# A change to a kernel

A Trainium2 kernel in Tile for eight cores. Each change is traced through the code before it is run; then its result is given, and at the end why.

## The kernel

This version passes the check below.

~~~python
import concourse.bass as bass
import concourse.tile as tile
from concourse import mybir
AF = mybir.ActivationFunctionType
ALU = mybir.AluOpType
BF = mybir.dt.bfloat16
FH = mybir.dt.float16
F32 = mybir.dt.float32
PSUM = bass.MemoryType.PSUM
ALLC = ("core_a", "core_b", "hbm")
CHUNKS = [256, 256]
L = 512
NE = 4
def input_shard_spec():
    return {
        "L0_attn_x": (("core_b", "hbm"), None, None),
        "L0_attn_dt_proj_w": ("core_a", None),
        "L0_attn_dt_proj_b": ("core_a",),
        "L0_attn_A_log": ("core_a", None),
        "L0_attn_D": ("core_a",),
        "L0_ffn_w1": (ALLC, None, None),
        "L0_ffn_b1": (ALLC, None),
        "L0_ffn_w2": (ALLC, None, None),
        "L0_ffn_ln_g": (ALLC, None),
        "L0_ffn_ln_b": (ALLC, None),
    }
def col(ap):
    return ap.unsqueeze(1)
def kernel(tc, ins, outs):
    nc = tc.nc
    out = outs[0]
    I = {k.replace("L0_attn_", "").replace("L0_ffn_", ""): v for k, v in ins.items()}
    V, S, G, P, Y = nc.vector, nc.scalar, nc.gpsimd, nc.tensor, nc.sync
    offs = [sum(CHUNKS[:i]) for i in range(len(CHUNKS))]
    NCH = len(CHUNKS)
    with tc.tile_pool(name="w", bufs=1) as w, \
            tc.tile_pool(name="k", bufs=2) as kp, \
            tc.tile_pool(name="ps", bufs=1, space=PSUM) as pp, \
            tc.manual_schedule():
        def psA(shape, dt=F32):
            return pp.tile(shape, dt, name="pa", tag="a", bufs=3)
        def psM(shape, dt=F32):
            return pp.tile(shape, dt, name="pm", tag="m", bufs=3)
        def psB(shape, dt=F32):
            return pp.tile(shape, dt, name="pb", tag="b", bufs=1)
        def sb(shape, dt, name):
            return w.tile(shape, dt, name=name)
        idb = sb([128, 128], BF, "idb")
        V.memset(idb[:], 1.0)
        wrm = sb([128, 512], BF, "wrm")
        V.memset(wrm[:], 0.0)
        xt = sb([128, 4, 128], BF, "xt")
        xsrc = I["x"][0].rearrange("(t p) d -> p t d", p=128)
        win = sb([128, 4, 128], BF, "win")
        cw = sb([128, 2, 4], BF, "cw")
        cb = sb([128, 2], BF, "cb")
        gb = sb([128, 2], BF, "gb")
        Al = sb([128, 16], BF, "Al")
        tD = sb([128, 2], BF, "tD")
        dtw = sb([128, 8], BF, "dtw")
        xpH = sb([128, 2, 256], BF, "xpH")
        xpD = sb([8, 256], BF, "xpD")
        w1n = sb([128, 4, 128], BF, "w1n")
        w2n = sb([128, 512], BF, "w2n")
        s3 = sb([128, 6], BF, "s3")
        opn = sb([128, 256], BF, "opn")
        cn = sb([8, 128], BF, "cn")
        b2r = sb([1, 1024], BF, "b2r")
        Y.dma_start(xt[:, 0:2], xsrc[:, 0:2])
        S.dma_start(xt[:, 2:4], xsrc[:, 2:4])
        G.dma_start(cw[:], I["conv_w"].rearrange("(h p) k -> p h k", p=128))
        S.preload_act_table_set("natural_log_exp_and_others")
        Y.dma_start(win[:], I["in_proj_w"].rearrange("(t p) d -> p t d", p=128))
        S.dma_start(gb[:, 0:1], col(I["ln_gamma"][:]))
        S.dma_start(gb[:, 1:2], col(I["ln_beta"][:]))
        Y.dma_start(Al[:], I["A_log"][:, :])
        G.affine_select(idb[:], idb[:], pattern=[[-1, 128]], compare_op=ALU.is_equal, fill=0.0, base=0,
                        channel_multiplier=1)
        Y.dma_start(xpH[:, 0, :], I["x_proj_w"][8:24, :].unsqueeze(0).to_broadcast([8, 16, 256]))
        Y.dma_start(xpH[:, 1, :], I["x_proj_w"][24:40, :].unsqueeze(0).to_broadcast([8, 16, 256]))
        Y.dma_start(dtw[:], I["dt_proj_w"][:, :])
        Y.dma_start(xpD[:], I["x_proj_w"][0:8, :])
        Y.dma_start(cb[:], I["conv_b"].rearrange("(h p) -> p h", p=128))
        Y.dma_start(tD[:, 0:1], col(I["dt_proj_b"][:]))
        Y.dma_start(tD[:, 1:2], col(I["D"][:]))
        Y.dma_start(w1n[:], I["w1"][0].rearrange("(t p) d -> p t d", p=128))
        Y.dma_start(w2n[:], I["w2"][0])
        Y.dma_start(s3[:, 0:1], col(I["ln_g"][0]))
        Y.dma_start(s3[:, 1:2], col(I["ln_b"][0]))
        Y.dma_start(s3[:, 2:6], I["b1"][0].rearrange("(t p) -> p t", p=128))
        Y.dma_start(opn[:], I["out_proj_w"][:, :])
        Y.dma_start(cn[:], I["centroids"][:, :])
        Y.dma_start(b2r[:], I["b2"][:, :].rearrange("e d -> (e d)").unsqueeze(0))
        hv = V.partition_id() // 4
        hp = P.partition_id() // 4
        eps = sb([128, 2], F32, "eps")
        V.memset(eps[:, 0:1], 1e-5)
        V.memset(eps[:, 1:2], 1e-10)
        idh = sb([128, 128], FH, "idh")
        V.tensor_copy(idh[:], idb[:])
        Z = sb([128, 248], FH, "Z")
        V.memset(Z[:], 0.0)
        V.memset(Z[:, 120:128], 1.0)
        G.affine_select(Z[:, 120:128], Z[:, 120:128], pattern=[[-16, 8]], compare_op=ALU.is_ge, fill=0.0, base=0,
                        channel_multiplier=1)
        G.affine_select(Z[:, 120:128], Z[:, 120:128], pattern=[[16, 8]], compare_op=ALU.is_ge, fill=0.0, base=15,
                        channel_multiplier=-1)
        ones1 = sb([1, 128], BF, "ones1")
        V.memset(ones1[:], 1.0)
        hT = sb([128, L + 3], FH, "hT")
        V.memset(hT[:, 0:3], 0.0)
        yr = [sb([128, 8, c // 8], FH, f"yr{i}") for i, c in enumerate(CHUNKS)]
        fall = [sb([c // 2, 8, 128], BF, f"fall{i}") for i, c in enumerate(CHUNKS)]
        rr = [sb([128, 8, c // 8], FH, f"rr{i}") for i, c in enumerate(CHUNKS)]
        Wall = sb([128, 8, 1028], BF, "Wall")
        with tc.collective(replica_groups=[list(range(8))],
                           shared_outs=[Wall[:]] + [t[:] for t in rr] + [t[:] for t in yr] + [t[:] for t in fall],
                           sems=1 + 3 * NCH) as cc:
            def send(i, dst, src, **kw):
                n = cc.remote_dma_broadcast_einops(dst, src, remote_sem=cc.sems[i], **kw)
                cc.wait_inc(cc.sems[i], n, acquire=[dst])
            def warm(n):
                pw = psB([128, 512])
                for _ in range(n):
                    P.matmul(pw[:], lhsT=wrm[:, 0:128], rhs=wrm[:], start=True, stop=True)
            warm(8)
            dg = sb([128, 2, 4, 128], BF, "dg")
            Wk = sb([128, 2, 4, 128], FH, "Wk")
            for hh in range(2):
                G.tensor_tensor(dg[:, hh], idb[:].unsqueeze(1).to_broadcast([128, 4, 128]),
                                cw[:, hh].unsqueeze(2).to_broadcast([128, 4, 128]), ALU.mult)
            st = sb([128, 4, 6], F32, "st")
            mv = sb([128, 4, 2], F32, "mv")
            for t in range(4):
                V.bn_stats(st[:, t, :], xt[:, t, :])
                V.bn_aggr(mv[:, t, :], st[:, t, :])
            lv = sb([128, 2, 4], F32, "lv")
            rs = sb([128, 2, 4], F32, "rs")
            Ae = sb([128, 16], F32, "Ae")
            S.activation(Ae[:], Al[:], AF.Exp)
            S.activation(lv[:, 0, :], mv[:, :, 1], AF.Ln, bias=eps[:, 1:2], scale=1.0 + 1e-5)
            S.activation(lv[:, 1, :], mv[:, :, 1], AF.Ln, bias=eps[:, 0:1])
            S.activation(rs[:], lv[:], AF.Exp, scale=-0.5)
            S.preload_act_table_set("silu_and_others")
            gbf = sb([128, 2], F32, "gbf")
            V.tensor_copy(gbf[:], gb[:])
            Ab = sb([128, 16], BF, "Ab")
            V.tensor_scalar(Ab[:], Ae[:], -1.0, None, ALU.mult)
            wzn = sb([128, 128], BF, "wzn")
            V.tensor_copy(wzn[:], win[:, bass.ds(hv + 2, 1), :].rearrange("p a b -> p (a b)"))
            hk = sb([128, 4, 128], FH, "hk")
            for t in range(4):
                V.tensor_scalar(hk[:, t, :], xt[:, t, :], mv[:, t, 0:1], rs[:, 0, t:t + 1], ALU.subtract, ALU.mult)
            pk = []
            for hh in range(2):
                pk.append(psM([128, 512]))
                P.matmul(pk[hh][:], lhsT=win[:, hh, :], rhs=dg[:, hh].rearrange("p a b -> p (a b)"), start=True, stop=True)
            pz = psM([128, 128], BF)
            P.transpose(pz[:], wzn[:], idb[:])
            pT = psA([128, 512], FH)
            for t in range(4):
                P.transpose(pT[:, t * 128:(t + 1) * 128], hk[:, t, :], idh[:])
            wz = sb([128, 128], BF, "wz")
            S.activation(wz[:], pz[:], AF.Copy)
            S.activation(Wk[:, 0].rearrange("p a b -> p (a b)"), pk[0][:], AF.Copy)
            V.tensor_scalar(hT[:, 3:], pT[:], gbf[:, 0:1], gbf[:, 1:2], ALU.mult, ALU.add)
            V.tensor_copy(Wk[:, 1].rearrange("p a b -> p (a b)"), pk[1][:])
            warm(2)
            cbf = sb([128, 2], F32, "cbf")
            V.tensor_copy(cbf[:], cb[:])
            xc = sb([128, 2, L], FH, "xc")
            zs = sb([128, L], FH, "zs")
            pzz = psA([128, L])
            P.matmul(pzz[:], lhsT=wz[:], rhs=hT[:, 3:], start=True, stop=True)
            S.activation(zs[:], pzz[:], AF.Silu)
            for hh in range(2):
                px = psA([128, L])
                for k in range(4):
                    P.matmul(px[:], lhsT=Wk[:, hh, k, :], rhs=hT[:, k:k + L], start=(k == 0), stop=(k == 3))
                S.activation(xc[:, hh, :], px[:], AF.Silu, bias=cbf[:, hh:hh + 1])
            S.preload_act_table_set("softplus")
            selA = sb([128, 16, 8, 16], BF, "selA")
            selE = sb([128, NE, 8, 16], FH, "selE")
            if NE:
                G.tensor_copy(selE[:].rearrange("p g j s -> p (g j) s"),
                              idb[:, 0:8 * NE].unsqueeze(2).to_broadcast([128, 8 * NE, 16]))
            for q in range(4):
                G.tensor_tensor(selA[:, 4 * q:4 * q + 4].rearrange("p g j s -> p (g j) s"),
                                idb[:, 32 * q:32 * q + 32].unsqueeze(2).to_broadcast([128, 32, 16]),
                                Ab[:].unsqueeze(1).to_broadcast([128, 32, 16]), ALU.mult)
            tDf = sb([128, 2], F32, "tDf")
            V.tensor_copy(tDf[:], tD[:])
            dD = sb([128, 128], FH, "dD")
            V.tensor_scalar(dD[:], idh[:], tDf[:, 1:2], 1.0 / 64, ALU.mult, ALU.mult)
            pd = psM([8, 128], BF)
            P.transpose(pd[:], dtw[:], idb[:])
            dtwT = sb([8, 128], BF, "dtwT")
            V.tensor_copy(dtwT[:], pd[:])
            px4 = psM([128, 4, 128], BF)
            for k in range(2):
                for hh in range(2):
                    P.transpose(px4[:, k * 2 + hh, :], xpH[:, k, hh * 128:hh * 128 + 128], idb[:])
            xpT = sb([128, 4, 128], BF, "xpT")
            V.tensor_copy(xpT[:], px4[:])
            pw = psM([128, 2, 128])
            for hh in range(2):
                P.matmul(pw[:, hh, :], lhsT=xpD[:, hh * 128:hh * 128 + 128], rhs=dtwT[:], start=True, stop=True)
            Wdt = sb([128, 2, 128], FH, "Wdt")
            V.tensor_copy(Wdt[:], pw[:])
            rk = sb([128, 4, 128], FH, "rk")
            for t in range(4):
                V.tensor_scalar(rk[:, t, :], xt[:, t, :], mv[:, t, 0:1], rs[:, 1, t:t + 1], ALU.subtract, ALU.mult)
            V.tensor_tensor(rk[:], rk[:], xt[:], ALU.add)
            pdt = psM([128, L])
            pB = psA([128, L])
            pC = psA([128, L])
            for hh in range(2):
                P.matmul(pdt[:], lhsT=Wdt[:, hh, :], rhs=xc[:, hh, :], start=(hh == 0), stop=(hh == 1))
            for k, pbc in ((0, pB), (1, pC)):
                for hh in range(2):
                    P.matmul(pbc[:], lhsT=xpT[:, 2 * k + hh, :], rhs=xc[:, hh, :], start=(hh == 0), stop=(hh == 1))
            Bs = sb([128, L], FH, "Bs")
            Cs = sb([128, L], FH, "Cs")
            sp = sb([128, L], F32, "sp")
            dth = sb([128, 2, L], BF, "dth")
            du = sb([128, L], FH, "du")
            V.tensor_scalar(Bs[:], pB[:], 0.125, None, ALU.mult)
            V.tensor_copy(Cs[:], pC[:])
            for c in range(NCH):
                sl = slice(offs[c], offs[c] + CHUNKS[c])
                S.activation(sp[:, sl], pdt[:, sl], AF.Softplus, bias=tDf[:, 0:1])
                V.scalar_tensor_tensor(du[:, sl], sp[:, sl], 0.125,
                                       xc[:, bass.ds(hv, 1), sl].rearrange("p a b -> p (a b)"), ALU.mult, ALU.mult)
                V.tensor_copy(dth[:, 0, sl], sp[:, sl])
                V.tensor_tensor(dth[:, 1, sl], sp[:, sl], dth[:, 0, sl], ALU.subtract)
            S.preload_act_table_set("natural_log_exp_and_others")
            dub = sb([128, 16, L], FH, "dub")
            for c in range(NCH):
                c0, n = offs[c], CHUNKS[c]
                for g in range(NE if c == 0 else 0, 16):
                    Y.dma_start(dub[:, g, c0:c0 + n],
                                du[8 * g:8 * g + 8, c0:c0 + n].unsqueeze(1).to_broadcast([8, 16, n]))
            pr = psM([128, 512], FH)
            for t in range(4):
                P.transpose(pr[:, t * 128:(t + 1) * 128], rk[:, t, :], idh[:])
            rT = sb([128, 512], FH, "rT")
            def prep_r():
                S.activation(rT[:], pr[:], AF.Copy)
                for c in range(NCH):
                    c0, n = offs[c], CHUNKS[c]
                    send(1 + 2 * NCH + c, rr[c][:], rT[:, c0:c0 + n].rearrange("p (s f) -> p s f", s=8),
                         rearrange="R p S f -> S p R f")
            s3f = sb([128, 6], F32, "s3f")
            pay = sb([128, 1028], BF, "pay")
            w1T = sb([128, 512], BF, "w1T")
            def prep_w1():
                p1 = psM([128, 512], BF)
                for t in range(4):
                    P.transpose(p1[:, t * 128:(t + 1) * 128], w1n[:, t, :], idb[:])
                G.tensor_copy(s3f[:], s3[:])
                S.activation(w1T[:], p1[:], AF.Copy)
                S.activation(pay[:, 0:512], p1[:], AF.Copy, scale=s3f[:, 0:1])
            def prep_w2():
                p2 = psM([128, 512], BF)
                for t in range(4):
                    P.transpose(p2[:, t * 128:(t + 1) * 128], w2n[:, t * 128:(t + 1) * 128], idb[:])
                S.activation(pay[:, 512:1024], p2[:], AF.Copy)
                p3 = psM([128, 4])
                for t in range(4):
                    P.matmul(p3[:, t:t + 1], lhsT=w1T[:, t * 128:(t + 1) * 128], rhs=s3[:, 1:2], start=True, stop=True)
                V.tensor_tensor(pay[:, 1024:1028], p3[:], s3f[:, 2:6], ALU.add)
            def send_w():
                send(0, Wall[:], pay[:], repeat="R p f -> S p R f")
            cf = sb([8, 128], F32, "cf")
            cst = sb([8, 8], F32, "cst")
            ch = sb([8, 2, 128], FH, "ch")
            rid = sb([128, 144], FH, "rid")
            oT = sb([128, 2, 144], FH, "oT")
            def prep_c():
                V.bn_stats(cst[:, 0:6], cn[:])
                V.bn_aggr(cst[:, 6:8], cst[:, 0:6])
                V.tensor_scalar(cf[:], cn[:], cst[:, 6:7], None, ALU.subtract)
                V.tensor_copy(ch[:, 0, :], cf[:])
                V.tensor_tensor(ch[:, 1, :], cf[:], ch[:, 0, :], ALU.subtract)
                V.tensor_copy(rid[:, 0:128], idh[:])
            def prep_o():
                pcc = psM([128, 2, 8], FH)
                for k in range(2):
                    P.transpose(pcc[:, k, :], ch[:, k, :], idh[0:8, 0:8])
                S.activation(rid[:, 128:144], pcc[:].rearrange("p a b -> p (a b)"), AF.Copy)
                po = psM([128, 2, 128], BF)
                for hh in range(2):
                    P.transpose(po[:, hh, :], opn[:, hh * 128:(hh + 1) * 128], idb[:])
                S.activation(oT[:, :, 0:128], po[:], AF.Copy, scale=64.0)
            def prep_m():
                pm2 = psM([128, 2, 8])
                for hh in range(2):
                    for k in range(2):
                        P.matmul(pm2[:, hh, :], lhsT=opn[:, hh * 128:(hh + 1) * 128],
                                 rhs=rid[:, 128 + 8 * k:136 + 8 * k], start=(k == 0), stop=(k == 1))
                V.tensor_scalar(oT[:, :, 128:136], pm2[:], 64.0, None, ALU.mult)
                V.scalar_tensor_tensor(oT[:, :, 136:144], pm2[:], 64.0, oT[:, :, 128:136], ALU.mult, ALU.subtract)
            bT = sb([8, 4, 128], BF, "bT")
            def prep_b():
                pb = psM([8, 4, 128], BF)
                for t in range(4):
                    P.transpose(pb[:, t, :], Wall[:, :, 1024 + t], idb[:])
                S.activation(bT[:], pb[:], AF.Copy)
            hs, yz, yps, pas = {}, {}, {}, {}
            seq = []
            for c in range(NCH):
                per = 512 // CHUNKS[c]
                seq += [(c, g0, per) for g0 in range(0, 16, per)]
            def decay(i):
                c, g0, per = seq[i]
                n, c0 = CHUNKS[c], offs[c]
                pa = psA([128, per * n])
                for j in range(per):
                    for k in range(2):
                        P.matmul(pa[:, j * n:(j + 1) * n], lhsT=selA[:, g0 + j].rearrange("p j s -> p (j s)"),
                                 rhs=dth[:, k, c0:c0 + n], start=(k == 0), stop=(k == 1))
                S.activation(pa[:], pa[:], AF.Exp)
                pas[i] = pa
            bts = {}
            def inputs_b(i):
                c, g0, per = seq[i]
                n, c0 = CHUNKS[c], offs[c]
                b = kp.tile([128, per, n], F32, name="bb", tag="bb", bufs=4)
                if c == 0 and g0 < NE:
                    pe = psM([128, per * n])
                    for j in range(per):
                        P.matmul(pe[:, j * n:(j + 1) * n], lhsT=selE[:, g0 + j].rearrange("p j s -> p (j s)"),
                                 rhs=du[:, c0:c0 + n], start=True, stop=True)
                    V.tensor_tensor(b[:], pe[:].rearrange("p (a b) -> p a b", a=per),
                                    Bs[:, c0:c0 + n].unsqueeze(1).to_broadcast([128, per, n]), ALU.mult)
                else:
                    G.tensor_tensor(b[:], dub[:, g0:g0 + per, c0:c0 + n],
                                    Bs[:, c0:c0 + n].unsqueeze(1).to_broadcast([128, per, n]), ALU.mult)
                bts[i] = b
            ylast = []
            def scans(i):
                c, g0, per = seq[i]
                n, c0 = CHUNKS[c], offs[c]
                if g0 == 0:
                    hs[c] = kp.tile([128, 16, n], FH, name=f"hs{c}", tag="hs")
                for j in range(per):
                    g = g0 + j
                    init = 0.0 if c == 0 else hs[c - 1][:, g, CHUNKS[c - 1] - 1:CHUNKS[c - 1]]
                    V.tensor_tensor_scan(hs[c][:, g, :], pas[i][:, j * n:(j + 1) * n], bts[i][:, j, :], init,
                                         ALU.mult, ALU.add)
                hC = kp.tile([128, per, n], FH, name="hC", tag="hC", bufs=3)
                V.tensor_tensor(hC[:], hs[c][:, g0:g0 + per, :],
                                Cs[:, c0:c0 + n].unsqueeze(1).to_broadcast([128, per, n]), ALU.mult)
                ylast.append((i, hC))
            def ysum():
                i, hC = ylast.pop(0)
                c, g0, per = seq[i]
                n, c0 = CHUNKS[c], offs[c]
                if g0 == 0:
                    yps[c] = psM([128, n])
                    P.matmul(yps[c][:], lhsT=dD[:], rhs=xc[:, bass.ds(hp, 1), c0:c0 + n], start=True, stop=False)
                for j in range(per):
                    g = g0 + j
                    P.matmul(yps[c][:], lhsT=Z[:, 120 - 8 * g:248 - 8 * g], rhs=hC[:, j, :], start=False,
                             stop=(g == 15))
            def gate(c):
                n, c0 = CHUNKS[c], offs[c]
                yz[c] = kp.tile([128, n], FH, name="yz", tag="yz")
                V.tensor_tensor(yz[c][:], yps[c][:], zs[:, c0:c0 + n], ALU.mult)
            def exchange(c):
                send(1 + c, yr[c][:], yz[c][:].rearrange("p (s f) -> p s f", s=8), rearrange="R p S f -> S p R f")
            def post(c):
                n, c0 = CHUNKS[c], offs[c]
                T, F = n // 2, n // 8
                d = {}
                N = min(512, 8 * T)
                def t_(shape, dt, name):
                    d[name] = kp.tile(shape, dt, name=name, tag=name)
                    return d[name]
                def s_proj():
                    px1 = d["px1"] = psM([T, 136])
                    lts = [yr[c][:, 4 * hh:4 * hh + 4, :].rearrange("p b f -> p (b f)") for hh in range(2)]
                    lr = rr[c][:, 0:4, :].rearrange("p b f -> p (b f)")
                    P.matmul(px1[:], lhsT=lr, rhs=rid[:, 0:136], start=True, stop=False)
                    P.matmul(px1[:, 128:136], lhsT=lr, rhs=rid[:, 136:144], start=False, stop=False)
                    for hh in range(2):
                        P.matmul(px1[:], lhsT=lts[hh], rhs=oT[:, hh, 0:136], start=False, stop=False)
                        P.matmul(px1[:, 128:136], lhsT=lts[hh], rhs=oT[:, hh, 136:144], start=False, stop=(hh == 1))
                def s_stats():
                    px1 = d["px1"]
                    s = t_([T, 48], F32, "ss")
                    V.bn_stats(s[:, 0:6], px1[:, 0:128])
                    V.bn_aggr(s[:, 6:8], s[:, 0:6])
                    S.activation(s[:, 16:17], s[:, 7:8], AF.Ln, bias=eps[0:T, 1:2], scale=1.0 + 1e-5)
                    S.activation(s[:, 17:18], s[:, 7:8], AF.Ln, bias=eps[0:T, 0:1])
                    S.activation(s[:, 18:20], s[:, 16:18], AF.Exp, scale=-0.5)
                    V.max(s[:, 8:16], px1[:, 128:136])
                    oh = t_([T, 8], BF, "oh")
                    V.tensor_scalar(oh[:], px1[:, 128:136], s[:, 8:9], None, ALU.is_equal)
                    D = t_([T, 8, T], BF, "D")
                    V.tensor_tensor(D[:], idb[0:T, 0:T].unsqueeze(1).to_broadcast([T, 8, T]),
                                    oh[:].unsqueeze(2).to_broadcast([T, 8, T]), ALU.mult)
                def s_mask():
                    px1, s, oh, D = d["px1"], d["ss"], d["oh"], d["D"]
                    xh = t_([T, 128], BF, "xh")
                    V.tensor_scalar(xh[:], px1[:, 0:128], s[:, 6:7], s[:, 18:19], ALU.subtract, ALU.mult)
                    V.tensor_scalar(s[:, 20:21], s[:, 8:9], s[:, 19:20], -80.0, ALU.mult, ALU.max)
                    po_ = psM([8, T], BF)
                    P.transpose(po_[:], oh[:], idb[0:T, 0:T])
                    pxm = psB([128, 8 * T])
                    for k in range(8 * T // N):
                        P.matmul(pxm[:, k * N:(k + 1) * N], lhsT=xh[:],
                                 rhs=D[:].rearrange("p e t -> p (e t)")[:, k * N:(k + 1) * N], start=True, stop=True)
                    S.activation(s[:, 21:22], s[:, 20:21], AF.Exp, scale=-1.0)
                    xm = t_([128, 8 * T], BF, "xm")
                    for k in range(8 * T // N):
                        S.activation(xm[:, k * N:(k + 1) * N], pxm[:, k * N:(k + 1) * N], AF.Copy)
                    ohT = t_([8, T], BF, "ohT")
                    V.tensor_copy(ohT[:], po_[:])
                def s_l1():
                    s, oh, xm, ohT, px1 = d["ss"], d["oh"], d["xm"], d["ohT"], d["px1"]
                    ph = psM([128, 4, T])
                    for t in range(4):
                        P.matmul(ph[:, t, :], lhsT=bT[:, t, :], rhs=ohT[:], start=True, stop=False)
                        for e in range(8):
                            P.matmul(ph[:, t, :], lhsT=Wall[:, e, t * 128:(t + 1) * 128],
                                     rhs=xm[:, e * T:(e + 1) * T], start=False, stop=(e == 7))
                    hr = t_([128, 4, T], BF, "hr")
                    S.activation(hr[:], ph[:], AF.Relu)
                    V.tensor_scalar(s[:, 22:23], s[:, 21:22], 1.0, None, ALU.add)
                    V.reciprocal(s[:, 23:24], s[:, 22:23])
                    V.tensor_scalar(s[:, 24:32], oh[:], s[:, 23:24], None, ALU.mult)
                    base = t_([T, 128], F32, "base")
                    V.tensor_scalar(base[:], px1[:, 0:128], s[:, 6:7], s[:, 19:20], ALU.subtract, ALU.mult)
                    V.tensor_tensor(base[:], px1[:, 0:128], base[:], ALU.add)
                def s_l2():
                    po2 = d["po2"] = psB([T, 8, 128])
                    for k in range(2):
                        P.matmul(po2[:, 4 * k:4 * k + 4, :].rearrange("p a b -> p (a b)"), lhsT=ones1[:, 0:T],
                                 rhs=b2r[:, 512 * k:512 * k + 512], start=True, stop=False)
                        for t in range(4):
                            P.matmul(po2[:, 4 * k:4 * k + 4, :], lhsT=d["hr"][:, t, :],
                                     rhs=Wall[:, 4 * k:4 * k + 4, 512 + t * 128:640 + t * 128], start=False,
                                     stop=(t == 3))
                def s_sel():
                    sel = t_([T, 8, 128], BF, "sel")
                    pf = d["pf"] = psM([T, 128])
                    for k in range(2):
                        V.tensor_tensor(sel[:, 4 * k:4 * k + 4], d["po2"][:, 4 * k:4 * k + 4],
                                        d["ss"][:, 24 + 4 * k:28 + 4 * k].unsqueeze(2).to_broadcast([T, 4, 128]), ALU.mult)
                        for e in range(4 * k, 4 * k + 4):
                            P.matmul(pf[:], lhsT=idb[0:T, 0:T], rhs=sel[:, e, :], start=(e == 0), stop=(e == 7))
                def s_out():
                    fin = t_([T, 128], BF, "fin")
                    V.tensor_tensor(fin[:], d["pf"][:], d["base"][:], ALU.add)
                    send(1 + NCH + c, fall[c][:], fin[:], repeat="R p f -> S p R f")
                    for b in range(4):
                        (Y if b < 2 else S).dma_start(out[b, c0:c0 + n, :].rearrange("(r f) d -> f r d", r=8),
                                                      fall[c][b * F:(b + 1) * F])
                return [s_proj, s_stats, s_mask, s_l1, s_l2, s_sel, s_out]
            NS = len(seq)
            todo = {1: [prep_r, prep_c], 2: [prep_w1], 3: [prep_w2], 4: [send_w, prep_o], 5: [prep_m]}
            pending = []
            firstof = {c: min(i for i, q in enumerate(seq) if q[0] == c) for c in range(NCH)}
            for i in range(NE // seq[0][2]):
                inputs_b(i)
            for i in range(2):
                decay(i)
            for i in range(2):
                if i >= NE // seq[0][2]:
                    inputs_b(i)
            for i in range(NS):
                c, g0, per = seq[i]
                if i + 2 < NS:
                    decay(i + 2)
                    if not (i + 2 < NE // seq[0][2]):
                        inputs_b(i + 2)
                scans(i)
                if i and seq[i][0] == seq[i - 1][0] and len(ylast) > 1:
                    ysum()
                if i + 1 == NS or seq[i + 1][0] != c:
                    while ylast:
                        ysum()
                    gate(c)
                    exchange(c)
                    if c == 0:
                        pass
                    pending += post(c)
                    skip = 1
                    continue
                for f in todo.get(i, []):
                    f()
                if c == 1 and i == firstof[1]:
                    prep_b()
                if pending and i > firstof[c]:
                    pending.pop(0)()
            while pending:
                pending.pop(0)()
~~~

## The check

Each version is built for the chip and then run in the instruction-level simulator with its race detector on. The run must end, and the outputs must be finite and agree with the reference within bounds. A version can fail by a data race, a semaphore race, a deadlock, NaN or inf, wrong values, a read of memory that it has not written, or a refusal by the build. The simulator fills memory that was never written with NaN and refuses most reads of bytes that still belong to an earlier tile. Tile gives a tile its slot at its first write; tiles of one tag take their slots in the order in which the code first writes them, while other ready work may be reordered; a deadlock over slots is found when the kernel is built.

## Change 1, to the kernel above

~~~diff
--- before.py
+++ after.py
@@ -65,14 +65,14 @@
         s3 = sb([128, 6], BF, "s3")
         opn = sb([128, 256], BF, "opn")
         cn = sb([8, 128], BF, "cn")
-        b2r = sb([1, 1024], BF, "b2r")
+        b2r = sb([8, 128], BF, "b2r")
         Y.dma_start(xt[:, 0:2], xsrc[:, 0:2])
         S.dma_start(xt[:, 2:4], xsrc[:, 2:4])
-        G.dma_start(cw[:], I["conv_w"].rearrange("(h p) k -> p h k", p=128))
-        S.preload_act_table_set("natural_log_exp_and_others")
-        Y.dma_start(win[:], I["in_proj_w"].rearrange("(t p) d -> p t d", p=128))
+        Y.dma_start(cw[:], I["conv_w"].rearrange("(h p) k -> p h k", p=128))
+        S.dma_start(win[:], I["in_proj_w"].rearrange("(t p) d -> p t d", p=128))
         S.dma_start(gb[:, 0:1], col(I["ln_gamma"][:]))
         S.dma_start(gb[:, 1:2], col(I["ln_beta"][:]))
+        S.preload_act_table_set("natural_log_exp_and_others")
         Y.dma_start(Al[:], I["A_log"][:, :])
         G.affine_select(idb[:], idb[:], pattern=[[-1, 128]], compare_op=ALU.is_equal, fill=0.0, base=0,
                         channel_multiplier=1)
@@ -90,7 +90,7 @@
         Y.dma_start(s3[:, 2:6], I["b1"][0].rearrange("(t p) -> p t", p=128))
         Y.dma_start(opn[:], I["out_proj_w"][:, :])
         Y.dma_start(cn[:], I["centroids"][:, :])
-        Y.dma_start(b2r[:], I["b2"][:, :].rearrange("e d -> (e d)").unsqueeze(0))
+        Y.dma_start(b2r[:], I["b2"][:, :])
         hv = V.partition_id() // 4
         hp = P.partition_id() // 4
         eps = sb([128, 2], F32, "eps")
@@ -105,8 +105,6 @@
                         channel_multiplier=1)
         G.affine_select(Z[:, 120:128], Z[:, 120:128], pattern=[[16, 8]], compare_op=ALU.is_ge, fill=0.0, base=15,
                         channel_multiplier=-1)
-        ones1 = sb([1, 128], BF, "ones1")
-        V.memset(ones1[:], 1.0)
         hT = sb([128, L + 3], FH, "hT")
         V.memset(hT[:, 0:3], 0.0)
         yr = [sb([128, 8, c // 8], FH, f"yr{i}") for i, c in enumerate(CHUNKS)]
@@ -133,14 +131,16 @@
             mv = sb([128, 4, 2], F32, "mv")
             for t in range(4):
                 V.bn_stats(st[:, t, :], xt[:, t, :])
+            for t in range(4):
                 V.bn_aggr(mv[:, t, :], st[:, t, :])
             lv = sb([128, 2, 4], F32, "lv")
             rs = sb([128, 2, 4], F32, "rs")
             Ae = sb([128, 16], F32, "Ae")
             S.activation(Ae[:], Al[:], AF.Exp)
             S.activation(lv[:, 0, :], mv[:, :, 1], AF.Ln, bias=eps[:, 1:2], scale=1.0 + 1e-5)
+            S.activation(rs[:, 0, :], lv[:, 0, :], AF.Exp, scale=-0.5)
             S.activation(lv[:, 1, :], mv[:, :, 1], AF.Ln, bias=eps[:, 0:1])
-            S.activation(rs[:], lv[:], AF.Exp, scale=-0.5)
+            S.activation(rs[:, 1, :], lv[:, 1, :], AF.Exp, scale=-0.5)
             S.preload_act_table_set("silu_and_others")
             gbf = sb([128, 2], F32, "gbf")
             V.tensor_copy(gbf[:], gb[:])
@@ -161,11 +161,22 @@
             for t in range(4):
                 P.transpose(pT[:, t * 128:(t + 1) * 128], hk[:, t, :], idh[:])
             wz = sb([128, 128], BF, "wz")
+            S.activation(Wk[:, 0].rearrange("p a b -> p (a b)"), pk[0][:], AF.Copy)
             S.activation(wz[:], pz[:], AF.Copy)
-            S.activation(Wk[:, 0].rearrange("p a b -> p (a b)"), pk[0][:], AF.Copy)
-            V.tensor_scalar(hT[:, 3:], pT[:], gbf[:, 0:1], gbf[:, 1:2], ALU.mult, ALU.add)
+            V.tensor_scalar(hT[:, 3:3 + 256], pT[:, 0:256], gbf[:, 0:1], gbf[:, 1:2], ALU.mult, ALU.add)
+            S.activation(hT[:, 3 + 256:], pT[:, 256:512], AF.Identity, scale=gbf[:, 0:1], bias=gbf[:, 1:2])
             V.tensor_copy(Wk[:, 1].rearrange("p a b -> p (a b)"), pk[1][:])
-            warm(2)
+            pd = psM([8, 128], BF)
+            P.transpose(pd[:], dtw[:], idb[:])
+            dtwT = sb([8, 128], BF, "dtwT")
+            px4 = psM([128, 4, 128], BF)
+            for k in range(2):
+                for hh in range(2):
+                    P.transpose(px4[:, k * 2 + hh, :], xpH[:, k, hh * 128:hh * 128 + 128], idb[:])
+            xpT = sb([128, 4, 128], BF, "xpT")
+            Wdt = sb([128, 2, 128], FH, "Wdt")
+            V.tensor_copy(dtwT[:], pd[:])
+            V.tensor_copy(xpT[:], px4[:])
             cbf = sb([128, 2], F32, "cbf")
             V.tensor_copy(cbf[:], cb[:])
             xc = sb([128, 2, L], FH, "xc")
@@ -178,6 +189,11 @@
                 for k in range(4):
                     P.matmul(px[:], lhsT=Wk[:, hh, k, :], rhs=hT[:, k:k + L], start=(k == 0), stop=(k == 3))
                 S.activation(xc[:, hh, :], px[:], AF.Silu, bias=cbf[:, hh:hh + 1])
+                if hh == 0:
+                    pw = psM([128, 2, 128])
+                    for k in range(2):
+                        P.matmul(pw[:, k, :], lhsT=xpD[:, k * 128:k * 128 + 128], rhs=dtwT[:], start=True, stop=True)
+                    V.tensor_copy(Wdt[:], pw[:])
             S.preload_act_table_set("softplus")
             selA = sb([128, 16, 8, 16], BF, "selA")
             selE = sb([128, NE, 8, 16], FH, "selE")
@@ -192,53 +208,51 @@
             V.tensor_copy(tDf[:], tD[:])
             dD = sb([128, 128], FH, "dD")
             V.tensor_scalar(dD[:], idh[:], tDf[:, 1:2], 1.0 / 64, ALU.mult, ALU.mult)
-            pd = psM([8, 128], BF)
-            P.transpose(pd[:], dtw[:], idb[:])
-            dtwT = sb([8, 128], BF, "dtwT")
-            V.tensor_copy(dtwT[:], pd[:])
-            px4 = psM([128, 4, 128], BF)
-            for k in range(2):
-                for hh in range(2):
-                    P.transpose(px4[:, k * 2 + hh, :], xpH[:, k, hh * 128:hh * 128 + 128], idb[:])
-            xpT = sb([128, 4, 128], BF, "xpT")
-            V.tensor_copy(xpT[:], px4[:])
-            pw = psM([128, 2, 128])
-            for hh in range(2):
-                P.matmul(pw[:, hh, :], lhsT=xpD[:, hh * 128:hh * 128 + 128], rhs=dtwT[:], start=True, stop=True)
-            Wdt = sb([128, 2, 128], FH, "Wdt")
-            V.tensor_copy(Wdt[:], pw[:])
             rk = sb([128, 4, 128], FH, "rk")
             for t in range(4):
                 V.tensor_scalar(rk[:, t, :], xt[:, t, :], mv[:, t, 0:1], rs[:, 1, t:t + 1], ALU.subtract, ALU.mult)
             V.tensor_tensor(rk[:], rk[:], xt[:], ALU.add)
+            cf = sb([8, 128], F32, "cf")
+            cst = sb([8, 8], F32, "cst")
+            ch = sb([8, 2, 128], FH, "ch")
+            rid = sb([128, 144], FH, "rid")
+            oT = sb([128, 2, 144], FH, "oT")
+            V.bn_stats(cst[:, 0:6], cn[:])
+            V.bn_aggr(cst[:, 6:8], cst[:, 0:6])
+            V.tensor_scalar(cf[:], cn[:], cst[:, 6:7], None, ALU.subtract)
+            V.tensor_copy(ch[:, 0, :], cf[:])
+            V.tensor_tensor(ch[:, 1, :], cf[:], ch[:, 0, :], ALU.subtract)
+            V.tensor_copy(rid[:, 0:128], idh[:])
             pdt = psM([128, L])
-            pB = psA([128, L])
-            pC = psA([128, L])
+            pBC = psB([128, 2, L])
+            pB, pC = pBC[:, 0, :], pBC[:, 1, :]
             for hh in range(2):
                 P.matmul(pdt[:], lhsT=Wdt[:, hh, :], rhs=xc[:, hh, :], start=(hh == 0), stop=(hh == 1))
             for k, pbc in ((0, pB), (1, pC)):
                 for hh in range(2):
-                    P.matmul(pbc[:], lhsT=xpT[:, 2 * k + hh, :], rhs=xc[:, hh, :], start=(hh == 0), stop=(hh == 1))
+                    P.matmul(pbc, lhsT=xpT[:, 2 * k + hh, :], rhs=xc[:, hh, :], start=(hh == 0), stop=(hh == 1))
             Bs = sb([128, L], FH, "Bs")
             Cs = sb([128, L], FH, "Cs")
             sp = sb([128, L], F32, "sp")
             dth = sb([128, 2, L], BF, "dth")
             du = sb([128, L], FH, "du")
-            V.tensor_scalar(Bs[:], pB[:], 0.125, None, ALU.mult)
-            V.tensor_copy(Cs[:], pC[:])
             for c in range(NCH):
                 sl = slice(offs[c], offs[c] + CHUNKS[c])
                 S.activation(sp[:, sl], pdt[:, sl], AF.Softplus, bias=tDf[:, 0:1])
+            S.preload_act_table_set("natural_log_exp_and_others")
+            def after_dt(c):
+                sl = slice(offs[c], offs[c] + CHUNKS[c])
                 V.scalar_tensor_tensor(du[:, sl], sp[:, sl], 0.125,
                                        xc[:, bass.ds(hv, 1), sl].rearrange("p a b -> p (a b)"), ALU.mult, ALU.mult)
                 V.tensor_copy(dth[:, 0, sl], sp[:, sl])
                 V.tensor_tensor(dth[:, 1, sl], sp[:, sl], dth[:, 0, sl], ALU.subtract)
-            S.preload_act_table_set("natural_log_exp_and_others")
+                V.tensor_scalar(Bs[:, sl], pBC[:, 0, sl], 0.125, None, ALU.mult)
+            after_dt(0)
             dub = sb([128, 16, L], FH, "dub")
             for c in range(NCH):
                 c0, n = offs[c], CHUNKS[c]
                 for g in range(NE if c == 0 else 0, 16):
-                    Y.dma_start(dub[:, g, c0:c0 + n],
+                    (S if c == 0 and g in (NE + 1, NE + 3) else Y).dma_start(dub[:, g, c0:c0 + n],
                                 du[8 * g:8 * g + 8, c0:c0 + n].unsqueeze(1).to_broadcast([8, 16, n]))
             pr = psM([128, 512], FH)
             for t in range(4):
@@ -271,18 +285,6 @@
                 V.tensor_tensor(pay[:, 1024:1028], p3[:], s3f[:, 2:6], ALU.add)
             def send_w():
                 send(0, Wall[:], pay[:], repeat="R p f -> S p R f")
-            cf = sb([8, 128], F32, "cf")
-            cst = sb([8, 8], F32, "cst")
-            ch = sb([8, 2, 128], FH, "ch")
-            rid = sb([128, 144], FH, "rid")
-            oT = sb([128, 2, 144], FH, "oT")
-            def prep_c():
-                V.bn_stats(cst[:, 0:6], cn[:])
-                V.bn_aggr(cst[:, 6:8], cst[:, 0:6])
-                V.tensor_scalar(cf[:], cn[:], cst[:, 6:7], None, ALU.subtract)
-                V.tensor_copy(ch[:, 0, :], cf[:])
-                V.tensor_tensor(ch[:, 1, :], cf[:], ch[:, 0, :], ALU.subtract)
-                V.tensor_copy(rid[:, 0:128], idh[:])
             def prep_o():
                 pcc = psM([128, 2, 8], FH)
                 for k in range(2):
@@ -359,6 +361,7 @@
                 if g0 == 0:
                     yps[c] = psM([128, n])
                     P.matmul(yps[c][:], lhsT=dD[:], rhs=xc[:, bass.ds(hp, 1), c0:c0 + n], start=True, stop=False)
+                P.matmul(yps[c][:], lhsT=wrm[:, 0:128], rhs=wrm[:, 0:n], start=False, stop=False)
                 for j in range(per):
                     g = g0 + j
                     P.matmul(yps[c][:], lhsT=Z[:, 120 - 8 * g:248 - 8 * g], rhs=hC[:, j, :], start=False,
@@ -374,6 +377,7 @@
                 T, F = n // 2, n // 8
                 d = {}
                 N = min(512, 8 * T)
+                last = c == NCH - 1
                 def t_(shape, dt, name):
                     d[name] = kp.tile(shape, dt, name=name, tag=name)
                     return d[name]
@@ -398,8 +402,15 @@
                     oh = t_([T, 8], BF, "oh")
                     V.tensor_scalar(oh[:], px1[:, 128:136], s[:, 8:9], None, ALU.is_equal)
                     D = t_([T, 8, T], BF, "D")
-                    V.tensor_tensor(D[:], idb[0:T, 0:T].unsqueeze(1).to_broadcast([T, 8, T]),
-                                    oh[:].unsqueeze(2).to_broadcast([T, 8, T]), ALU.mult)
+                    def mkD(eng, e0, e1):
+                        eng.tensor_tensor(D[:, e0:e1], idb[0:T, 0:T].unsqueeze(1).to_broadcast([T, e1 - e0, T]),
+                                          oh[:, e0:e1].unsqueeze(2).to_broadcast([T, e1 - e0, T]), ALU.mult)
+                    if last:
+                        mkD(G, 5, 8)
+                        mkD(V, 0, 5)
+                        warm(7)
+                    else:
+                        mkD(G, 0, 8)
                 def s_mask():
                     px1, s, oh, D = d["px1"], d["ss"], d["oh"], d["D"]
                     xh = t_([T, 128], BF, "xh")
@@ -407,6 +418,8 @@
                     V.tensor_scalar(s[:, 20:21], s[:, 8:9], s[:, 19:20], -80.0, ALU.mult, ALU.max)
                     po_ = psM([8, T], BF)
                     P.transpose(po_[:], oh[:], idb[0:T, 0:T])
+                    ohT = t_([8, T], BF, "ohT")
+                    V.tensor_copy(ohT[:], po_[:])
                     pxm = psB([128, 8 * T])
                     for k in range(8 * T // N):
                         P.matmul(pxm[:, k * N:(k + 1) * N], lhsT=xh[:],
@@ -414,61 +427,69 @@
                     S.activation(s[:, 21:22], s[:, 20:21], AF.Exp, scale=-1.0)
                     xm = t_([128, 8 * T], BF, "xm")
                     for k in range(8 * T // N):
-                        S.activation(xm[:, k * N:(k + 1) * N], pxm[:, k * N:(k + 1) * N], AF.Copy)
-                    ohT = t_([8, T], BF, "ohT")
-                    V.tensor_copy(ohT[:], po_[:])
+                        if last and k:
+                            V.tensor_copy(xm[:, k * N:(k + 1) * N], pxm[:, k * N:(k + 1) * N])
+                        else:
+                            S.activation(xm[:, k * N:(k + 1) * N], pxm[:, k * N:(k + 1) * N], AF.Copy)
                 def s_l1():
                     s, oh, xm, ohT, px1 = d["ss"], d["oh"], d["xm"], d["ohT"], d["px1"]
                     ph = psM([128, 4, T])
+                    hr = t_([128, 4, T], BF, "hr")
                     for t in range(4):
                         P.matmul(ph[:, t, :], lhsT=bT[:, t, :], rhs=ohT[:], start=True, stop=False)
                         for e in range(8):
                             P.matmul(ph[:, t, :], lhsT=Wall[:, e, t * 128:(t + 1) * 128],
                                      rhs=xm[:, e * T:(e + 1) * T], start=False, stop=(e == 7))
-                    hr = t_([128, 4, T], BF, "hr")
-                    S.activation(hr[:], ph[:], AF.Relu)
+                        if t % 2:
+                            S.activation(hr[:, t - 1:t + 1], ph[:, t - 1:t + 1], AF.Relu)
                     V.tensor_scalar(s[:, 22:23], s[:, 21:22], 1.0, None, ALU.add)
                     V.reciprocal(s[:, 23:24], s[:, 22:23])
-                    V.tensor_scalar(s[:, 24:32], oh[:], s[:, 23:24], None, ALU.mult)
+                    gt = t_([T, 8], BF, "gt")
+                    V.tensor_scalar(gt[:], oh[:], s[:, 23:24], None, ALU.mult)
+                    V.tensor_scalar(s[:, 24:25], s[:, 19:20], 1.0, None, ALU.add)
+                    V.scalar_tensor_tensor(s[:, 25:26], s[:, 6:7], -1.0, s[:, 19:20], ALU.mult, ALU.mult)
                     base = t_([T, 128], F32, "base")
-                    V.tensor_scalar(base[:], px1[:, 0:128], s[:, 6:7], s[:, 19:20], ALU.subtract, ALU.mult)
-                    V.tensor_tensor(base[:], px1[:, 0:128], base[:], ALU.add)
+                    S.activation(base[:], px1[:, 0:128], AF.Identity, scale=s[:, 24:25], bias=s[:, 25:26])
                 def s_l2():
+                    pg = psM([8, T], BF)
+                    P.transpose(pg[:], d["gt"][:], idb[0:T, 0:T])
+                    gtT = t_([8, T], BF, "gtT")
+                    V.tensor_copy(gtT[:], pg[:])
                     po2 = d["po2"] = psB([T, 8, 128])
                     for k in range(2):
-                        P.matmul(po2[:, 4 * k:4 * k + 4, :].rearrange("p a b -> p (a b)"), lhsT=ones1[:, 0:T],
-                                 rhs=b2r[:, 512 * k:512 * k + 512], start=True, stop=False)
                         for t in range(4):
                             P.matmul(po2[:, 4 * k:4 * k + 4, :], lhsT=d["hr"][:, t, :],
-                                     rhs=Wall[:, 4 * k:4 * k + 4, 512 + t * 128:640 + t * 128], start=False,
+                                     rhs=Wall[:, 4 * k:4 * k + 4, 512 + t * 128:640 + t * 128], start=(t == 0),
                                      stop=(t == 3))
                 def s_sel():
                     sel = t_([T, 8, 128], BF, "sel")
                     pf = d["pf"] = psM([T, 128])
+                    P.matmul(pf[:], lhsT=d["gtT"][:], rhs=b2r[:], start=True, stop=False)
                     for k in range(2):
                         V.tensor_tensor(sel[:, 4 * k:4 * k + 4], d["po2"][:, 4 * k:4 * k + 4],
-                                        d["ss"][:, 24 + 4 * k:28 + 4 * k].unsqueeze(2).to_broadcast([T, 4, 128]), ALU.mult)
+                                        d["gt"][:, 4 * k:4 * k + 4].unsqueeze(2).to_broadcast([T, 4, 128]), ALU.mult)
                         for e in range(4 * k, 4 * k + 4):
-                            P.matmul(pf[:], lhsT=idb[0:T, 0:T], rhs=sel[:, e, :], start=(e == 0), stop=(e == 7))
+                            P.matmul(pf[:], lhsT=idb[0:T, 0:T], rhs=sel[:, e, :], start=False, stop=(e == 7))
                 def s_out():
                     fin = t_([T, 128], BF, "fin")
                     V.tensor_tensor(fin[:], d["pf"][:], d["base"][:], ALU.add)
                     send(1 + NCH + c, fall[c][:], fin[:], repeat="R p f -> S p R f")
                     for b in range(4):
-                        (Y if b < 2 else S).dma_start(out[b, c0:c0 + n, :].rearrange("(r f) d -> f r d", r=8),
+                        (Y if b < 2 or not last else S).dma_start(out[b, c0:c0 + n, :].rearrange("(r f) d -> f r d", r=8),
                                                       fall[c][b * F:(b + 1) * F])
                 return [s_proj, s_stats, s_mask, s_l1, s_l2, s_sel, s_out]
             NS = len(seq)
-            todo = {1: [prep_r, prep_c], 2: [prep_w1], 3: [prep_w2], 4: [send_w, prep_o], 5: [prep_m]}
+            todo = {1: [prep_r], 2: [prep_w1], 3: [prep_w2], 4: [send_w, prep_o], 5: [prep_m]}
             pending = []
             firstof = {c: min(i for i, q in enumerate(seq) if q[0] == c) for c in range(NCH)}
-            for i in range(NE // seq[0][2]):
-                inputs_b(i)
             for i in range(2):
                 decay(i)
             for i in range(2):
-                if i >= NE // seq[0][2]:
-                    inputs_b(i)
+                inputs_b(i)
+            sl0 = slice(0, CHUNKS[0])
+            V.tensor_copy(Cs[:, sl0], pBC[:, 1, sl0])
+            after_dt(1)
+            V.tensor_copy(Cs[:, CHUNKS[0]:], pBC[:, 1, CHUNKS[0]:])
             for i in range(NS):
                 c, g0, per = seq[i]
                 if i + 2 < NS:
@@ -494,5 +515,6 @@
                     prep_b()
                 if pending and i > firstof[c]:
                     pending.pop(0)()
+            warm(7)
             while pending:
                 pending.pop(0)()
~~~

### Trace

1. Hunks in order.
 - `b2r` becomes [8,128] and its DMA drops the flattening. `cw` moves to `Y`, `win` to `S`, and the table preload moves down. `ones1` goes.
 - `bn_stats` and `bn_aggr` are split into two loops; `rs` is computed in halves.
 - The `hT` evacuation is split between V and S. `warm(2)` goes. `pd`, `px4` and `pw` move up (tag m).
 - The `prep_c` body is inlined earlier.
 - `pB`/`pC` become one `pBC` on tag b (2 banks).
 - The `du`/`dth`/`Bs` work becomes `after_dt(c)`. `after_dt(0)` runs before the `dub` loop; `after_dt(1)` and the `Cs` copies run just before the main loop. Two `dub` DMAs go to S.
 - `ysum` gains a zero matmul.
 - In `post`: `mkD` on G/V, more `warm`, `ohT` earlier, `xm` split, `hr` in halves, `gt`/`gtT`/`pg`, a new `base`, and b2 moved into `pf`.
 - `inputs_b` for the first two trips now follows `decay`.

2. Loads. The old flattening gave 1024 = 8·128, so `b2[:, :]` is [8,128] and fits the new tile. `cw` moves to a hardware-generated DMA, which per the Trainium skill's DMA page cannot cast. The neighbouring weights already go into BF tiles through `Y`, but the dtype of `conv_w` itself is not printed. That leaves a small doubt only.

3. `rs`: `rs[:, 0, :]` is written by its own Exp before `hk` reads it, and `rs[:, 1, :]` before `rk` does. Both read `lv` halves written above them. Correct.

4. `hT` split: V writes columns 3..258 from `pT[:, 0:256]`, and S writes 259..514 from `pT[:, 256:512]`. Together these are 512 columns. Do V and S collide in the one bank of `pT`? Same-bank accesses of two engines in one tile are serialised by the framework, so this closes. The scale and bias are `gbf`, [128,1] F32, legal for an activation.

5. Tag m early on, 3 slots: `pk0`, `pk1`, `pz` fill them. `pd` needs a slot, and `S.activation(Wk[:, 0]...)` releases `pk0`. `px4` and `pw` follow the release of `pk1` and `pz`. `dtwT` is copied on V before `pw`'s matmuls in program order, and `Wdt` before `pdt`. None of these releases waits on a later PE instruction, so there is no cycle.

6. Tag b: `pBC` is 2·512·4 = 4096 bytes, two banks, the same size as `po2` ([128,8,128] F32). The total is 3+3+2 = 8 banks. `pBC`'s last reader is the second `Cs` copy. The next tag b tile is `pxm` in post(0) at i = 11, well after it. That closes.

7. `after_dt`. Its writes are `V.scalar_tensor_tensor(du[:, sl], sp[:, sl], 0.125, ...)`, then `dth[:, 0, sl]`, `dth[:, 1, sl]` and `Bs[:, sl]`. With `CHUNKS = [256, 256]`, c = 0 writes columns 0..255 and c = 1 writes 256..511. `after_dt(0)` is called before `dub` is allocated. `after_dt(1)` is called only after `inputs_b(0)`, `inputs_b(1)` and the first `Cs` copy. Does anything read chunk 1 of `du` in between?

8. The `dub` loop stands directly after `after_dt(0)` and still reads `for c in range(NCH):`.
 - Trip c = 0: g runs 4..15 and reads `du[8g:8g+8, 0:256]`. g = 5 and 7 go on S, the rest on Y. Those bytes are written by `after_dt(0)`.
 - Trip c = 1, first g = 0: `c0 = 256`, `n = 256`, source `du[0:8, 256:512]`. Middle, g = 8: `du[64:72, 256:512]`. Last, g = 15: `du[120:128, 256:512]`.

 No instruction traced before these sixteen DMAs writes columns 256..511 of `du`. The tile is allocated once with `bufs=1`, and its only writer is `after_dt`.

9. Could the dependency tracker put the write first? Dependencies follow the order in which the code issues accesses. The DMA comes first and the `after_dt(1)` write later, so the edge between them is write-after-read: V waits for the DMA, never the reverse. The DMA's source has no producer to wait on for these columns. Every schedule that honours the edges therefore copies chunk 1 of `du` before it exists. It is an ordered read, so it is not a race.

10. Is the value used? For c = 1, `inputs_b` takes the else branch: `G.tensor_tensor(b[:], dub[:, g0:g0 + per, 256:512], Bs...)`. Nothing refills `dub`. The unwritten fill, NaN, would go into `b`, the scans, `hC`, `yps[1]` and the second half of the output.

11. Other chunk-1 values: `dth` for c = 1 is first read outside `after_dt(1)` by `decay(8)`, issued at i = 6, after `after_dt(1)`. `Bs` and `Cs` chunk 1 are likewise read after their writes. `inputs_b(0)` and `inputs_b(1)` use `selE` with `du[:, 0:256]`, which is ready. Only `dub` is misplaced.

12. `ysum`: the zero matmul lies between the `start=True` of `dD` and the `stop`. `wrm` is all zeros, so it adds 0. At i = 1 `yps[0]` is opened first. Harmless.

13. `post`.
 - `mkD` splits experts 0..4 on V and 5..7 on G, covering 8; all operands are SBUF, so G is allowed.
 - `xm` halves have N = 512, one bank each for S and V.
 - `hr` halves read `ph` while PE fills later quarters of the same bank; the framework orders them, and a later `start` clears status bits, not data, as the Trainium skill's PSUM page states.
 - `base` = x(1+r) − m·r equals x + (x−m)·r.
 - `gtT`ᵀ·`b2r` gives the gated bias once, in a group opened with `start=True`.
 - `po2` now opens each bank at t = 0.
 - `gt` in bfloat16 costs a relative rounding of about 2⁻⁹, small.

14. Slots in `post(0)`: `yps[1]` and `px1` hold two of tag m. `po_`, then `ph`, use the third; `px1` is freed at `base`, then `pg` and `pf` fit. `warm(7)` after the loop takes tag b once `sel` has read `po2`. No deadlock is visible.

15. Weighing: the certain fault is the chunk-1 `dub` DMAs reading `du[:, 256:512]` before `after_dt(1)` writes it. It is met early, on every schedule, before any arithmetic can spread the fill. The conv_w dtype and gate rounding are minor next to it. The forecast is a read of memory never written; if the simulator only notices the fill value, it would show as NaN instead.

Verdict before the run: it reads memory that it has not written, or goes out of bounds (chance of passing: 3 in 100).

### Result

The version read memory that it had not written, or went out of bounds.

~~~text
concourse.bass_interp.WorkerFailure: Worker process crashed during simulation: 1 (exit code 1), 2 (exit code 1), 3 (exit code 1), 4 (exit code 1), 5 (exit code 1), 6 (exit code 1), 7 (exit code 1), 8 (exit code 1)
Worker 1 raised RuntimeError: Attempt to read data for sbuf tensor du_311 (id: 67) accessed memory that's uninitialized
(The other workers' errors are in this exception's `raised`, and on stderr.)
~~~

## Trying a fix

Steps 8 and 9 of the trace name this fault: the message's uninitialized sbuf tensor `du_311` is `du`, whose columns 256..511 the sixteen chunk-1 `dub` DMAs copy. A repair must issue those DMAs after `after_dt(1)`, which keeps the change's deferral of the chunk-1 work.

~~~diff
--- before.py
+++ after.py
@@ -250,9 +250,10 @@
             after_dt(0)
             dub = sb([128, 16, L], FH, "dub")
-            for c in range(NCH):
+            def load_dub(c):
                 c0, n = offs[c], CHUNKS[c]
                 for g in range(NE if c == 0 else 0, 16):
                     (S if c == 0 and g in (NE + 1, NE + 3) else Y).dma_start(dub[:, g, c0:c0 + n],
                                 du[8 * g:8 * g + 8, c0:c0 + n].unsqueeze(1).to_broadcast([8, 16, n]))
+            load_dub(0)
             pr = psM([128, 512], FH)
             for t in range(4):
@@ -490,4 +491,5 @@
             V.tensor_copy(Cs[:, sl0], pBC[:, 1, sl0])
             after_dt(1)
+            load_dub(1)
             V.tensor_copy(Cs[:, CHUNKS[0]:], pBC[:, 1, CHUNKS[0]:])
             for i in range(NS):
~~~

Each chunk of `du` now has its writer ahead of its DMAs, and `dub` columns 256..511 are first read by `inputs_b(8)`, issued at i = 6. The twelve chunk-0 DMAs stay in place. No tile or semaphore is added, and the moved DMAs sit on `Y` before any output store. The remaining risk is a later fault that the early stop hid, in the slots of tags m and b or in the rewritten `post`; counting them shows none. Chance of passing: 88 in 100.

The patched version passed the check.

The run confirms that the unwritten read of `du` was the only fault the check met; the patched version was not run on a chip. The patch cures it: the sixteen chunk-1 DMAs now wait for the chunk-1 write, and it adds no other order. It gives up only their early issue, which had no valid data to copy. `after_dt(1)` stays deferred, and the printed code shows no other place to mend.

## Why change 1 failed

Of the writes to its bytes, a read waits only for those issued before it; a write issued later can only wait for the read. The framework takes its dependencies from the order in which the code issues the accesses. In the kernel before the change one loop wrote both chunks of `du` ahead of the `dub` loop, and that protected these lines.

The result on a chip would be wrong too (not run): it would copy leftover bytes into `dub`, and nothing refills them before the second chunk uses them.

The trace in hindsight. Steps 7 to 10 decided it, with the cause correctly named. The message also settles step 15's alternative: the read itself is refused, before NaN spreads. Step 13 gives the splits of `mkD` and `xm` as if they held for both chunks; they hold only where `last` is true. In `post(0)` G makes all eight experts of `D` and S copies both halves of `xm`, which has no bearing on the result. The doubt in step 2 about the dtype of `conv_w`, which is not printed, and the bfloat16 `gt` of step 13 are both still in the patched version, which passed, so neither fails the check.

To carry over. When a loop that fills a buffer chunk by chunk is split into calls at different places, list every reader of that buffer and check that each chunk's read is issued after the call that writes that chunk.
